# A change to a kernel

A Trainium2 kernel in raw Bass. Each change is traced through the code before it is run; then its result is given, and at the end why.

## The kernel

This version passes the check below. Parts that the changes do not touch are left out, as marked.

~~~python
from contextlib import ExitStack
import numpy as np
import concourse.bass as bass
from concourse import mybir
ALU = mybir.AluOpType
ACT = mybir.ActivationFunctionType
AX = mybir.AxisListType
F32 = mybir.dt.float32
F32R = mybir.dt.float32r
# ... lines 10 to 15 stand in the diff
NSEQ, SEQ = 4, 256
T = NSEQ * SEQ
NB = T // P
HALF = 512
NH = T // HALF
EPS = 1e-5
HEADS, GROUPS, HD = 16, 4, 16
KV = GROUPS * HD
HJ = HEADS // GROUPS
PAIRS = GROUPS // 2
QB = SEQ // P
NEXP, TOPK, INTER = 32, 4, 96
NCH, CINTER = 16, 128
SMALL = 0.05
NPAIR = NEXP // 2
OVER = T * TOPK // P - 1
TILES = NEXP + OVER
BOTH = 2 * (INTER + CINTER)
SHIFT = 2 * INTER
PW = SHIFT + BOTH
PAIR_W = KC * PW + 3 * D
OVER_W = KC * BOTH + 2 * D
PSLOTS, OSLOTS = 12, 16
XROW = D + 2 * NEXP
# ... lines 40 to 46 stand in the diff
SEGC = SEQ + 2 * PADC
SEGS = SEQ + 1
FI = 688
FB = [(m * P, min(P, FI - m * P)) for m in range((FI + P - 1) // P)]
LUT = 16
FM, UP = FB[-1][0], P // 2
BW = UP + FB[-1][1]
LUTW = KC * (2 * FM + BW) + len(FB) * D
LCH = 865
assert LUTK * LCH >= LUTW
START = 5
class Core:
    def __init__(self, nc, ctx):
        self.nc, self.ctx, self.used, self.at, self.size = nc, ctx, [], {}, {}
# ... lines 61 to 63 left out
    def counters(self, prefix, names, by):
        found = [self.sem(prefix + n) for n in names.split()]
# ... lines 66 to 74 left out
    def sb(self, ctx, name, shape, dt=F32):
        made = ctx.enter_context(self.nc.sbuf_tensor(name, shape, dt))
        self.size[made.name] = 4 * int(np.prod(shape[1:]))
        self.at[made.name] = self.nc.sbuf_base - self.size[made.name]
        return made
    def over(self, name, shape, under, dt=F32, skip=0):
        assert skip + np.prod(shape[1:]) * 4 <= self.size[under.name] and self.size[under.name] % 32 == 0
        return self.nc.alloc_sbuf_tensor_at(name, shape, dt, offset=self.at[under.name] + skip)
    def sb_twice(self, ctx, name, shape, over, over_shape):
# ... lines 84 to 86 left out
        return under, self.nc.alloc_sbuf_tensor_at(over, over_shape, F32R, offset=self.nc.sbuf_base - size)
# ... lines 88 to 91 left out
def keep_awake(e, g, bank, times):
    for _ in range(times):
        e.matmul(bank.rearrange("p (a q) -> p a q", q=P), g.ident[:, :],
                 g.ident[:, :].unsqueeze(1).broadcast_to([P, HALF // P, P]), start=True, stop=True)
def constants(c, g):
    nc = c.nc
    s_set, s_const = c.sem("s_set"), c.sem("s_const")
    with nc.Block() as block:
        @block.gpsimd
        def _(e):
            e.memset(g.ident[:, :], 0.0).then_inc(s_set, 1)
            e.iota(g.iota_l[:, :], [[1, LUT]], base=0, channel_multiplier=0,
# ... lines 104 to 106 left out
            e.affine_select(out=g.ident[:, :], in_=g.ident[:, :], compare_op=ALU.not_equal, fill=1.0,
                            base=0, pattern=[[-1, P]], channel_multiplier=1).then_inc(s_const, 1)
            e.wait_ge(s_const, 3)
def layernorm(c, g, name, src, feat, loads=None, beside=None, xn=None, table=None):
    nc = c.nc
    sem = lambda n: c.sem(f"{name}_{n}")
    s_stat, s_aggr, s_var, s_sd, s_r, s_xn, s_tp, s_ev = map(sem, "stat aggr var sd r xn tp ev".split())
    with ExitStack() as ctx:
        stats = c.sb(ctx, name + "_stats", [P, NB, 6])
        mv = c.sb(ctx, name + "_mv", [P, NB, 2])
        sm = c.sb(ctx, name + "_sm", [P, 5, NB])
        xn = c.sb(ctx, name + "_xn", [P, NB, D]) if xn is None else xn
        ps = c.ps(ctx, name + "_ps", [P, KC, T])
        var, sd, r, q = (sm[:, i, :] for i in range(4))
        with nc.Block() as block:
# ... lines 122 to 126 left out
            def _(e):
# ... lines 128 to 131 left out
                for n in range(NB):
                    e.wait_ge(s_stat, n + 1)
                    e.bn_aggr(mv[:, n, :], stats[:, n, :]).then_inc(s_aggr, 1)
                e.wait_ge(s_aggr, NB)
                e.tensor_scalar(var, mv[:, :, 1], EPS, None, ALU.add).then_inc(s_var, 1)
                e.wait_ge(s_sd, 1)
                e.reciprocal(r, sd).then_inc(s_r, 1)
                e.wait_ge(s_r, 1)
                e.tensor_tensor(q, r, r, ALU.mult).then_inc(s_r, 1)
                e.wait_ge(s_r, 2)
                e.tensor_tensor(q, q, var, ALU.mult).then_inc(s_r, 1)
                e.wait_ge(s_r, 3)
                e.tensor_scalar(q, q, -0.5, 1.5, ALU.mult, ALU.add).then_inc(s_r, 1)
                e.wait_ge(s_r, 4)
                e.tensor_tensor(r, r, q, ALU.mult).then_inc(s_r, 1)
                e.wait_ge(s_r, 5)
                for n in range(NB):
                    e.tensor_scalar(xn[:, n, :], src[:, n, :], mv[:, n, 0:1], r[:, n:n + 1],
                                    ALU.subtract, ALU.mult).then_inc(s_xn, 1)
                e.wait_ge(s_tp, NB * KC)
                e.tensor_copy(feat[:, 1, :], ps[:, 1, :]).then_inc(s_ev, 1)
            @block.scalar
            def _(e):
                e.wait_ge(s_var, 1)
                e.activation(sd, var, ACT.Sqrt).then_inc(s_sd, 1)
# ... lines 157 to 167 left out
def attention(c, g, wt, beside):
    nc = c.nc
    sem = c.sem
# ... lines 171 to 175 left out
    s_mx, s_pe, s_ri, s_x = c.counters("at_", "mx pe ri x", nc.vector)
    s_ex, s_oe, s_pa = c.counters("at_", "ex oe pa", nc.scalar)
# ... lines 178 to 180 left out
    with ExitStack() as ctx:
# ... lines 182 to 189 left out
        only = c.sb(ctx, "only", [P, 2])
# ... lines 191 to 199 left out
        sps = c.ps(ctx, "sps", [P, 2, GROUPS, SEQ])
# ... lines 201 to 205 left out
        FIRST = len(pieces) // NH
# ... lines 207 to 211 left out
        bank = [t % 4 if t < FIRST + 8 else 1 for t in range(len(pieces))]
# ... lines 213 to 235 left out
        with nc.Block() as block:
# ... lines 237 to 240 left out
            def _(e):
# ... lines 242 to 282 left out
                def step(b, i):
# ... lines 284 to 291 left out
            def _(e):
# ... lines 293 to 371 left out
                def step(b, i):
# ... lines 373 to 390 left out
            def _(e):
                def unpack(t):
                    what, at = pieces[t][0], BANKS[bank[t]]
# ... lines 394 to 408 left out
                e.scalar_tensor_tensor(kl[:, :], kps, wt.bkv[0:KV, 0:1], kh[:, :].bitcast(F32), ALU.add,
                                       ALU.subtract).then_inc(s_kl, 1)
                for i in range(KC):
                    e.wait_ge(s_qh, i + 1)
                    e.scalar_tensor_tensor(ql[:, i, :], qps[i], wt.bq[:, i:i + 1], qh[:, i, :].bitcast(F32), ALU.add,
                                           ALU.subtract).then_inc(s_ql, 1)
# ... lines 415 to 417 left out
                def maximum(n, u, s):
                    e.wait_ge(s_sc, START + n + 1)
                    e.tensor_reduce(mx[:, u, :], sps[:, u % 2, :, :], AX.X, ALU.max, negate=True).then_inc(s_mx, 1)
                def inverse(n, u, s):
                    e.wait_ge(s_ex, START + n + 1)
                    e.reciprocal(ri[:, u, :], rs[:, u, :]).then_inc(s_ri, 1)
                def copy_out(n, u, s):
                    e.wait_ge(s_pt, START + n + 1)
                    e.wait_ge(s_pv, START + n - 1)
                    kbs = slice(0, QB - u % 2)
                    e.tensor_copy(pT[:, u % 2, kbs, :, :], tps[:, kbs, :, :]).then_inc(s_pe, 1)
                def residual(q, qb):
                    e.wait_ge(s_op, START + q + 1)
                    xs = g.x[:, bass.ds(q, 1), :].rearrange("p a d -> p (a d)")
                    e.tensor_tensor(xs, mps[:, 0:D], xs, ALU.add).then_inc(s_x, 1)
                    e.wait_ge(s_x, START + q + 1)
                    e.bn_stats(g.stats[:, bass.ds(q, 1), :].rearrange("p a d -> p (a d)"), xs).then_inc(s_bn, 1)
                def step(b, i):
# ... lines 436 to 445 left out
                all_steps(e, step)
            @block.scalar
            def _(e):
                def unpack(t):
                    what, at = pieces[t][0], BANKS[bank[t]]
# ... lines 451 to 453 left out
                    if what == "k":
                        _, p, h = pieces[t]
                        for a in range(2):
                            i = e.activation(kk[:, p, a, half(h)], at, ACT.Copy, scale=only[:, a:a + 1])
                        i.then_inc(s_ea, 1)
                    elif what == "v":
                        e.activation(v[:, :, :], at.rearrange("p (n w) -> p n w", n=NB), ACT.Copy).then_inc(s_ea, 1)
                    else:
                        _, p, h, j = pieces[t]
                        e.activation(qs[:, p, j, half(h)], at, ACT.Copy).then_inc(s_ea, 1)
                e.preload_act_table_set("exp_and_others")
                e.wait_ge(s_k, 1)
                e.activation(kh[:, :], kps, ACT.Identity, bias=wt.bkv[0:KV, 0:1]).then_inc(s_kh, 1)
                e.wait_ge(s_kl, 1)
                e.activation(vT[KV:P, :], kvps[KV:P, :], ACT.Identity, bias=wt.bkv[KV:P, 0:1]).then_inc(s_v, 1)
                for i in range(KC):
                    e.wait_ge(s_q, i + 1)
                    e.activation(qh[:, i, :], qps[i], ACT.Identity, bias=wt.bq[:, i:i + 1]).then_inc(s_qh, 1)
# ... lines 472 to 474 left out
                def second_copy(n, u, s):
                    if u % 2:
                        e.wait_ge(s_pt, START + n + 1)
                        e.wait_ge(s_pv, START + n - 1)
                        e.activation(pT[:, u % 2, 1, :, :], tps[:, 1, :, :], ACT.Copy).then_inc(s_pa, 1)
                def exps(n, u, s):
                    e.wait_ge(s_mx, START + n + 1)
                    e.wait_ge(s_pt, START + n - (START - 1))
                    for gg in range(GROUPS):
                        a = e.activation(prob[:, u % NP, gg, :], sps[:, u % 2, gg, :], ACT.Exp,
                                         bias=mx[:, u, gg:gg + 1],
                                         accum_out=rs[:, u, gg:gg + 1])
                    a.then_inc(s_ex, 1)
                def heads_out(q, qb):
                    e.wait_ge(s_pv, START + (q + 1) * HJ)
                    e.wait_ge(s_op, START + q - 1)
                    e.activation(oT[:, qb, :, :].rearrange("p k t -> p (k t)"), ops[:, 0:HP * P],
                                 ACT.Copy).then_inc(s_oe, 1)
                def step(b, i):
# ... lines 494 to 496 left out
                        second_copy(*at)
                    if at := unit(b, i, SCORES):
                        exps(*at)
                    if at := block_end(b, i, VALUES):
                        heads_out(*at)
                all_steps(e, step)
HIGH = 3.0e38
ROWS_SKIP, W_SKIP = 68160, 8192
# ... lines 505 to 513 stand in the diff
    s_xs = sem("xs_out")
    s_wp2 = [sem(f"ex_wp{i}") for i in range(PSLOTS)]
    s_wo2 = [sem(f"ex_wo{i}") for i in range(OSLOTS)]
    XG = 6
    s_xg = [sem(f"ex_xg{i}") for i in range(XG)]
    s_sc = g.scattered
    s_pl = sem("sl_pl")
    s_z, lut_in, s_lf = sem("ex_z"), sem("ex_lut_in"), sem("ex_lf")
    s_tx, s_xc, s_gu, s_si, s_wm, s_ws, s_a, s_ta, s_ac, s_d, s_yc = map(
        sem, [f"ex_{n}" for n in "tx xc gu si wm ws a ta ac d yc".split()])
    s_eqt, s_leq, s_ad = sem("sl_eqt"), sem("lut_eq"), sem("lut_ad")
    wring = c.sb(ctx, "wring", [P, PSLOTS * PAIR_W])
    lt = c.sb(ctx, "lt", [P, 2, LCH + 3])
    eq = c.sb(ctx, "eq", [P, 4, LCH + 3], BF16)
    lut_i = c.over("lut_i", [P, LUTW], wring, I32, skip=4 * (PSLOTS - 8) * PAIR_W)
    lut_n = c.sb(ctx, "lut_n", [P, LUTK * LCH + 3], BF16)
    xnw = c.sb(ctx, "xnw", [P, NB, XROW])
    mv, sm = c.sb(ctx, "ln2_mv", [P, NB, 2]), c.sb(ctx, "ln2_sm", [P, 4, NB])
    var, sd, r, q = (sm[:, i, :] for i in range(4))
    taken = (PSLOTS - 5) * PAIR_W * 4
    def temporary(name, shape, dt=F32):
        nonlocal taken
        made = c.over(name, shape, wring, dt, skip=taken)
        taken += 4 * int(np.prod(shape[1:]))
        return made
    lg, rest = (temporary(n, [P, NB, NEXP + TOPK]) for n in ("lg", "rest"))
# ... lines 540 to 551 stand in the diff
    cnt = temporary("cnt", [P, NEXP, 7])
    nfl, ovb, dd = (temporary(n, [P, NEXP]) for n in ("nfl", "ovb", "dd"))
# ... lines 554 to 563 stand in the diff
    cmp = c.over("cmp", [P, OVER, NEXP], lt)
    li, ri = (c.sb(ctx, n, [P, TILES + 1], I32) for n in ("li", "yi"))
    iod = c.sb(ctx, "iod", [P, TOPK + TILES + 1])
    gw, mean, off = c.sb(ctx, "gw", [P, KC, D]), c.sb(ctx, "mean", [P, P]), c.sb(ctx, "off", [P, KC, P])
    xg = c.sb(ctx, "xg", [P, XG, XROW])
    xT = c.sb(ctx, "xT", [P, 2, D])
    si = c.sb(ctx, "si", [P, 2, INTER + CINTER])
    wm, ws = c.sb(ctx, "wm", [P, 2, 2, NEXP]), c.sb(ctx, "wsc", [P, 2, 2])
    a = c.over("a", [P, 2, 2, P], g.feat)
# ... lines 573 to 581 stand in the diff
    rows = [P, TOPK, NB // NH, D]
    g.rows_at, g.w_at = c.at[wring.name] + ROWS_SKIP, c.at[wring.name] + W_SKIP
    g.rows0 = c.over("rows_sum0", rows, wring, skip=ROWS_SKIP)
    g.wh = c.over("wh_in", [P, KC, 2 * DI], wring, F32R, skip=W_SKIP)
    g.wl = c.over("wl_in", [P, KC, 2 * DI], wring, F32R, skip=W_SKIP + 8 * KC * DI)
    win = c.over("win_raw", [P, KC, 2 * DI], wring, skip=4 * 4 * PAIR_W)
    def over_at(i):
        k = i % OSLOTS
        return 4 * PAIR_W + k * OVER_W if k < 11 else (k - 11) * OVER_W
# ... lines 591 to 611 left out
    def table_items(s):
        n, steps = LUT * LUTK, TILES - 3
# ... lines 614 to 617 left out
    def load_rows(e, parts):
        for i in range(TILES - YB, TILES):
            e.wait_ge(s_sc[i % YB], 16 * (i // YB + 1))
        for j in parts:
            e.dma_start(g.rows0[:, j, :, :], dram["ys"][j * ROWS:j * ROWS + HALF, :]
                        .rearrange("(n p) d -> p n d", p=P)).then_inc(g.rows_in[j], 16)
    with nc.Block() as block:
        @block.sync
        def _(e):
# ... lines 627 to 632 left out
            e.wait_ge(s_ri, 1)
# ... lines 634 to 641 left out
            for i in range(OVER):
# ... lines 643 to 647 left out
            e.wait_ge(s_d, WIN_FREE)
            e.dma_start(win[:, :, :], dram["fm_in_wT"].rearrange("(k p) n -> p k n", p=P)).then_inc(g.win_in, 16)
            load_rows(e, range(TOPK // 2))
        @block.scalar
        def _(e):
            e.wait_ge(s_var, 1)
            e.activation(sd, var, ACT.Sqrt).then_inc(s_sd, 1)
            e.preload_act_table_set("exp_and_others")
            for b in range(NB // 2):
# ... lines 657 to 665 stand in the diff
            for k in range(KC):
                e.activation(off[:, k, :], mean[:, :], ACT.Identity, scale=wt.ln[:, 1, k:k + 1]).then_inc(s_of, 1)
            e.wait_ge(s_sh, 1)
# ... lines 669 to 692 stand in the diff
                e.activation(lut_n[:, k * LCH:w], lut_i[:, k * LCH:w], ACT.Copy).then_inc(s_lf, 1)
            def copy_x(t):
                e.wait_ge(s_tx, t + 1)
                if t >= 2:
                    e.wait_ge(s_gu, t - 1)
                e.activation(xT[:, t % 2, :], xps[:, t % 2, 0:D], ACT.Copy).then_inc(s_xc, 1)
            def silu(t):
                e.wait_ge(s_gu, t + 1)
                if t >= 2:
                    e.wait_ge(s_a, t - 1)
                if second(t):
                    e.activation(si[:, t % 2, INTER:], gups[:, t % 2, 0:CINTER], ACT.Silu)
                    e.activation(si[:, t % 2, 0:INTER], gups[:, t % 2, BOTH - INTER:BOTH], ACT.Silu).then_inc(s_si, 1)
                else:
                    e.activation(si[:, t % 2, :], gups[:, t % 2, INTER:SHIFT + CINTER], ACT.Silu).then_inc(s_si, 1)
            def copy_a(t):
# ... lines 709 to 711 left out
                e.activation(aT[:, t % 2, :, :].rearrange("p k t -> p (k t)"), aps[:, t % 2, 0:2 * P],
                             ACT.Copy).then_inc(s_ac, 1)
            def copy_y(t):
# ... lines 715 to 717 left out
                e.activation(y[:, t % YB, :], yps[:, t % 2, 0:D], ACT.Copy).then_inc(s_yc, 1)
            copy_x(0)
            copy_x(1)
            for s in range(TILES + 2):
                if s < TILES:
                    silu(s)
                if 0 <= s - 1 < TILES:
                    copy_a(s - 1)
                if s + 2 < TILES:
# ... lines 727 to 729 left out
            load_rows(e, range(TOPK // 2, TOPK))
        @block.vector
        def _(e):
            for n in range(NB):
                e.bn_aggr(mv[:, n, :], g.stats[:, n, :]).then_inc(s_aggr, 1)
            e.wait_ge(s_aggr, NB)
            e.tensor_scalar(var, mv[:, :, 1], EPS, None, ALU.add).then_inc(s_var, 1)
            e.wait_ge(s_sd, 1)
            e.reciprocal(r, sd).then_inc(s_r, 1)
            e.wait_ge(s_r, 1)
            e.tensor_tensor(q, r, r, ALU.mult).then_inc(s_r, 1)
            e.wait_ge(s_r, 2)
            e.tensor_tensor(q, q, var, ALU.mult).then_inc(s_r, 1)
            e.wait_ge(s_r, 3)
            e.tensor_scalar(q, q, -0.5, 1.5, ALU.mult, ALU.add).then_inc(s_r, 1)
# ... lines 745 to 761 stand in the diff
            for n in range(NB):
                e.match_replace(rest[:, n, :], m8[:, n, :], lg[:, n, :], -HIGH).then_inc(s_mr, 1)
            e.wait_ge(s_mr, NB)
            e.tensor_scalar(mask2[:, :, :], rest[:, :, 0:NEXP], -HIGH, None, ALU.is_equal).then_inc(s_mk, 1)
            e.wait_ge(s_ex, 1)
            e.scalar_tensor_tensor(me[:, :, :], rest[:, :, 0:NEXP], -HIGH, xp[:, :, :], ALU.is_equal,
# ... lines 768 to 787 stand in the diff
            e.tensor_tensor_scan(ovend[:, :], ones[:, 0:NEXP], nfl[:, :], 0.0, ALU.mult, ALU.add).then_inc(s_sl, 1)
            e.wait_ge(s_sl, 3)
            e.tensor_tensor(ovb[:, :], ovend[:, :], nfl[:, :], ALU.subtract).then_inc(s_sl, 1)
            e.wait_ge(s_sl, 4)
            e.scalar_tensor_tensor(dd[:, :], ovb[:, :], float(P), e2[:, :], ALU.mult, ALU.add).then_inc(s_sl, 1)
            e.wait_ge(s_sl, 5)
            e.scalar_tensor_tensor(t1[:, :, :], rps[:, 0:NB, :], float(P), dd[:, :].unsqueeze(1)
                                   .broadcast_to([P, NB, NEXP]), ALU.is_ge, ALU.mult).then_inc(s_sl, 1)
            e.wait_ge(s_sl, 6)
            e.tensor_tensor(t1[:, :, :], rps[:, 0:NB, :], t1[:, :, :], ALU.add).then_inc(s_sl, 1)
            e.wait_ge(s_sl, 7)
            e.tensor_tensor(t2[:, :, :], t1[:, :, :], mask2[:, :, :], ALU.mult).then_inc(s_sl, 1)
            e.wait_ge(s_sl, 8)
            e.wait_ge(s_cc, 1)
            e.tensor_tensor(key[:, :, :], t2[:, :, :], e1m[:, :, :], ALU.add).then_inc(s_sl, 1)
            e.wait_ge(s_sl, 9)
            for n in range(NB):
                e.max(v8[:, n, :], key[:, n, :]).then_inc(s_sl, 1)
            e.wait_ge(s_sl, 17)
            e.tensor_scalar(slot[:, :, :], v8[:, :, 0:TOPK], 1.0, None, ALU.subtract).then_inc(s_sl, 1)
            e.wait_ge(s_sl, 18)
            e.tensor_scalar(slot[:, :, :], slot[:, :, :], P - 1, None, ALU.bitwise_and).then_inc(s_sl, 1)
            e.wait_ge(s_sl, 19)
            e.tensor_copy(lane[:, :, :], slot[:, :, :]).then_inc(s_sl, 1)
            e.wait_ge(s_sl, 20)
            e.scalar_tensor_tensor(tl[:, :, :], v8[:, :, 0:TOPK], 1.0, lane[:, :, :], ALU.subtract,
                                   ALU.subtract).then_inc(s_sl, 1)
            e.tensor_scalar(lneg[:, :, :], lane[:, :, :], -1.0, None, ALU.mult).then_inc(s_va, 1)
# ... lines 816 to 822 stand in the diff
                                tl[:, n, :].unsqueeze(2).broadcast_to(wide), ALU.is_equal).then_inc(s_eqt, 1)
            e.wait_ge(s_ls, 1)
# ... lines 825 to 833 stand in the diff
            e.scalar_tensor_tensor(spare[:, :], tsum[:, :], 0.0, iod[:, TOPK:], ALU.is_equal, ALU.mult).then_inc(s_ts, 1)
            e.wait_ge(s_ts, 3)
            e.wait_ge(s_li, 1)
            e.tensor_reduce(far[:, :], plane[:, :, :].rearrange("p j t -> p t j"), AX.X, ALU.add).then_inc(s_ts, 1)
            e.wait_ge(s_ts, 5)
            e.tensor_tensor(far[:, :], far[:, :], spare[:, :], ALU.add).then_inc(s_ts, 1)
            e.wait_ge(s_ts, 6)
            e.tensor_tensor(ri[:, :], far[:, :], li[:, :], ALU.add).then_inc(s_ri, 1)
            e.wait_ge(s_wp, 1)
            e.tensor_tensor(wt.w_out[:, :, :], gw[:, :, :], wps[:, 0:1, :].broadcast_to([P, KC, D]),
                            ALU.subtract).then_inc(s_wo, 1)
            e.scalar_tensor_tensor(wt.b_out[:, :], wps[:, 1, :], float(D), wt.b_out[:, :], ALU.mult,
                                   ALU.add).then_inc(s_wo, 1)
            e.tensor_tensor(cmp[:, :, :], ovend[:, :].unsqueeze(1).broadcast_to([P, OVER, NEXP]),
                            ioo[:, :].unsqueeze(2).broadcast_to([P, OVER, NEXP]), ALU.is_le).then_inc(s_ox, 1)
# ... lines 849 to 851 left out
            e.tensor_scalar(ovx[:, :], ovx[:, :], float(NEXP - 1), None, ALU.min).then_inc(s_ox, 1)
            e.wait_ge(s_ox, 3)
            e.tensor_copy(ovi[:, :], ovx[:, :]).then_inc(s_oi, 1)
            e.tensor_tensor(own[:, :, :], ioe[:, :].unsqueeze(1).broadcast_to([P, OVER, NEXP]),
                            ovx[:, :].unsqueeze(2).broadcast_to([P, OVER, NEXP]), ALU.is_equal).then_inc(s_eq, 1)
            def chosen(t):
# ... lines 858 to 863 left out
                e.tensor_tensor(wm[:, b, :, :], xg[:, t % XG, D:].rearrange("p (a e) -> p a e", a=2),
                                own[:, i, :].unsqueeze(1).broadcast_to([P, 2, NEXP]), ALU.mult).then_inc(s_wm, 1)
                e.wait_ge(s_wm, i + 1)
                e.tensor_reduce(ws[:, b, :], wm[:, b, :, :], AX.X, ALU.add).then_inc(s_ws, 1)
            def hidden(t):
# ... lines 869 to 881 left out
                e.scalar_tensor_tensor(a[:, b, 0, 0:INTER], gups[:, b, ul:ul + INTER], w1, si[:, b, 0:INTER],
                                       ALU.mult, ALU.mult)
                e.scalar_tensor_tensor(a[:, b, 1, :], gups[:, b, us:us + CINTER], w2, si[:, b, INTER:],
                                       ALU.mult, ALU.mult).then_inc(s_a, 1)
            def equal(m):
# ... lines 887 to 892 left out
                else:
# ... lines 894 to 896 left out
                    e.tensor_scalar(eq[:, n % 4, 0:LCH], part, float(l), None, ALU.is_equal).then_inc(s_leq, 1)
# ... lines 898 to 910 left out
            for s in range(TILES):
# ... lines 912 to 920 left out
            e.wait_ge(s_d, TILES)
            for p in WPARTS:
                e.tensor_copy(g.wh[:, :, p], win[:, :, p]).then_inc(g.s_wh, 1)
            for i, p in enumerate(WPARTS):
                e.wait_ge(g.s_wh, i + 1)
                e.tensor_tensor(g.wl[:, :, p], win[:, :, p], g.wh[:, :, p].bitcast(F32), ALU.subtract).then_inc(g.s_wl, 1)
        @block.gpsimd
        def _(e):
            small = dict(allow_small_or_imprecise_dtypes=True)
            e.memset(lg[:, :, NEXP:], HIGH).then_inc(s_pad, 1)
            e.memset(mean[:, :], 1.0 / D).then_inc(s_1d, 1)
            e.memset(ones[:, :], 1.0).then_inc(s_k1, 1)
            e.wait_ge(s_k1, 1)
            e.tensor_copy(ones2[:, :], ones[:, :]).then_inc(s_k1, 1)
            e.affine_select(out=iop[:, :], in_=ones[:, :], compare_op=ALU.is_gt, fill=0.0, base=0, pattern=[[1, P]],
                            channel_multiplier=-1).then_inc(s_k1, 1)
            e.wait_ge(s_k1, 3)
            e.tensor_copy(tri2[:, :], iop[:, :]).then_inc(s_k1, 1)
            e.wait_ge(s_k1, 4)
            e.iota(e1[:, :], [[P, NEXP]], base=1, channel_multiplier=0, **small).then_inc(s_k1, 1)
            e.iota(e2[:, :], [[-P, NEXP]], base=(NEXP - 1) * P, channel_multiplier=0, **small).then_inc(s_k1, 1)
            e.iota(ioh[:, :], [[P, 7]], base=P, channel_multiplier=0, **small).then_inc(s_k1, 1)
# ... lines 943 to 959 stand in the diff
                    e.wait_ge(s_a, t - XG + 1)
                e.indirect_dma_start(xg[:, t % XG, :], None, dram["xs"],
                                     bass.IndirectOffsetOnAxis(ap=li[:, t:t + 1], axis=0)).then_inc(s_xg[t % XG], 16)
            def scatter(t):
                e.wait_ge(s_yc, t + 1)
                if t == 0:
                    e.wait_ge(s_ri, 1)
                e.indirect_dma_start(dram["ys"], bass.IndirectOffsetOnAxis(ap=ri[:, t:t + 1], axis=0),
                                     y[:, t % YB, :], None).then_inc(s_sc[t % YB], 16)
            for t in range(XG):
                gather(t)
            for s in range(TILES + 3):
                if s + XG < TILES:
                    gather(s + XG)
                if 0 <= s - 3:
                    scatter(s - 3)
            e.memset(wm[:, 0, 0, 0:1], 0.0)
        @block.tensor
        def _(e):
# ... lines 979 to 1009 stand in the diff
            e.matmul(rps[:, 1:, :], ones2[:, :], mask2[:, 0, :].unsqueeze(1).broadcast_to([P, NB, NEXP]), start=True,
                     stop=False, skip_group_check=True)
            e.matmul(rps[:, 1:NB, :], tri2[:, :], mask2[:, 1:, :], start=False, stop=False, skip_group_check=True)
            for n in range(1, NB):
# ... lines 1014 to 1033 stand in the diff
                    e.wait_ge(s_xc, t - 1)
                for k in range(KC):
                    mm = e.transpose(xps[:, t % 2, k * P:(k + 1) * P], xg[:, t % XG, k * P:(k + 1) * P], g.ident[:, :])
                mm.then_inc(s_tx, 1)
            def gate_up(t):
                e.wait_ge(s_xc, t + 1)
                if t >= 2:
                    e.wait_ge(s_a, t - 1)
                    e.wait_ge(s_si, t - 1)
                wait_weights(e, t)
                both = weights(t)[0]
                for k in range(KC):
                    mm = e.matmul(gups[:, t % 2, 0:BOTH], xT[:, t % 2, k * P:(k + 1) * P], both[k], start=k == 0,
                                  stop=k == KC - 1)
                mm.then_inc(s_gu, 1)
            def turn_a(t):
# ... lines 1050 to 1052 left out
                for k in range(2):
                    mm = e.transpose(aps[:, t % 2, k * P:(k + 1) * P], a[:, t % 2, k, :], g.ident[:, :])
# ... lines 1055 to 1063 left out
            e.wait_ge(s_li, 1)
# ... lines 1065 to 1067 left out
            for s in range(TILES + 2):
                if s < TILES:
                    gate_up(s)
                if 0 <= s - 1 < TILES:
                    turn_a(s - 1)
                if s + 2 < TILES:
# ... lines 1074 to 1077 left out
NHS = HALF // SEQ
# ... lines 1079 to 1082 left out
BROWS, CROWS = 3, 5
# ... lines 1084 to 1089 left out
LPARTS = [slice(i * LUTW // 8, (i + 1) * LUTW // 8) for i in range(8)]
WPARTS = [slice(i * D, (i + 1) * D) for i in range(2 * DI // D)]
# ... lines 1092 to 1096 left out
class Side:
    def __init__(self, program):
        self.program, self.due = program, -1
    def advance(self, step):
        while self.due <= step:
# ... lines 1102 to 1136 left out
def dt_weights(e, dram, dr, sc):
    e.dma_start(sc.xp[:, :, :], dram[dr + "_xproj_wT"].rearrange("(k p) n -> p k n", p=P)).then_inc(sc.xp_in, 16)
    e.dma_start(sc.dtw[:, :], dram[dr + "_dt_wT"]).then_inc(sc.xp_in, 16)
def mamba(c, g, dram, wt, ws, acc, hh, hl, xn, sc, first_weights):
    nc = c.nc
    sem = lambda n: c.sem("mb_" + n)
    by_seq = lambda ap: ap.rearrange("p (b s) -> p b s", s=SEQ)
    s_ys = g.rows_in + [sem(f"ys{i}") for i in range(TOPK)]
    s_yx = [sem(f"yx{h}") for h in range(NH)]
    s_st, s_ag, s_va, s_sd, s_in1, s_xn, s_tp, s_ft = map(sem, "st ag va sd in1 xn tp ft".split())
    s_in, s_h, s_hh, s_hl, s_wp = map(sem, "in h hh hl wp".split())
    s_wh, s_wl = g.s_wh, g.s_wl
    s_pad, s_A, s_dg, s_res, s_lh, s_ll = map(sem, "pad A dg res lh ll".split())
# ... lines 1150 to 1155 left out
    s_rb, s_rc = ([sem(f"row_{n}{i}") for i in range(w)] for n, w in (("b", BROWS), ("c", CROWS)))
    s_dd, s_yt, s_yb = map(sem, "dd yt yb".split())
    s_da, s_ub, s_sc, s_hv, s_hp, s_av, s_ap, s_sk, s_g, s_om, s_oa = map(
        sem, "da ub sc hv hp av ap sk g om oa".split())
    xi, sz, dt, u, raw, e1 = sc.xi, sc.sz, sc.dt, sc.u, sc.raw, sc.e1
    RB, RC, uB, hS, hV, hP = sc.RB, sc.RC, sc.uB, sc.hS, sc.hV, sc.hP
    with ExitStack() as ctx:
# ... lines 1163 to 1172 left out
        HB = NB // NH
        mv, sm = c.sb(ctx, "ln3_mv", [P, NB, 2]), c.sb(ctx, "ln3_sm", [P, 4, NB])
# ... lines 1175 to 1196 left out
        def conv_tensor(e, k, m):
# ... lines 1198 to 1200 left out
            for t in range(PADC):
# ... lines 1202 to 1204 left out
                mm = e.matmul(S1[:, :], sc.dg[:, m, t, :], raw[:, m % 2, :, o:o + SEQ], start=False, stop=t == PADC - 1,
                              skip_group_check=True)
# ... lines 1207 to 1291 left out
        def sum_tensor(e, k, d):
            e.wait_ge(s_mx, DB * k + d + 1)
            e.wait_ge(s_ln, DB * k + d + 1)
            e.matmul(DTB[d][:, :], g.ident[:, :], u[:, d, :], start=False, stop=True,
                     skip_group_check=True).then_inc(s_dt, 1)
# ... lines 1297 to 1311 left out
        def last_out_tensor(e):
# ... lines 1313 to 1316 left out
            for m in range(KC):
                for q in range(2):
                    e.matmul(LB[m][:, :], sc.wo[:, q, m * P:(m + 1) * P], sz[:, k % 2, q, :], start=q == 0, stop=False,
                             skip_group_check=True)
# ... lines 1321 to 1387 left out
        def newest_tap(e, k, m):
# ... lines 1389 to 1392 left out
            e.activation(by_seq(S1[:, :]), raw[:, m % 2, :, PADC:PADC + SEQ], ACT.Identity, bias=w.cvb[:, m:m + 1],
                         scale=w.cvw[:, m, PADC:DCONV]).then_inc(s_nt, 1)
# ... lines 1395 to 1399 left out
        def skip(e, pair, b):
# ... lines 1401 to 1408 left out
            if pair == LASTPAIR:
                mm = e.matmul(ya[b][:, :], sc.dgd[:, d, :], xi[:, seg % 2, d, :], start=True, stop=False,
                              skip_group_check=True)
            else:
                for q in range(HALF // P):
                    at = slice(q * P, (q + 1) * P)
                    mm = e.matmul(ya[b][:, at], xi[:, seg % 2, d, at], sc.dgd[:, d, :], start=q == 0, stop=False,
                                  skip_group_check=True)
# ... lines 1417 to 1439 left out
        def diagonals(e, m):
            e.wait_ge(s_c, DB)
            for t in range(PADC):
                e.activation(sc.dg[:, m, t, :], g.ident[:, :], ACT.Identity,
                             scale=ws[1].cvw[:, m, t:t + 1]).then_inc(s_dg, 1)
# ... lines 1445 to 1703 left out
        with nc.Block() as block:
# ... lines 1705 to 1764 left out
            def _(e):
# ... lines 1766 to 1789 left out
                def take(m):
# ... lines 1791 to 1794 left out
                    e.activation(xi[:, 0, m, :], XB[m % 2][:, :], ACT.Identity, bias=ws[0].cvb[:, m:m + 1],
                                 scale=ws[0].cvw[:, m, PADC:DCONV]).then_inc(s_tap, 1)
# ... lines 1797 to 1824 left out
                for n in range(STEPS):
# ... lines 1826 to 1843 left out
                    e.activation(to[:, :, rest], by_seq(dt[:, d, :])[:, :, rest], ACT.Exp,
                                 scale=ws[seg // 2].A[:, d, r % DS:r % DS + 1]).then_inc(s_da, 2 if stays else 1)
# ... lines 1846 to 1850 left out
            def _(e):
# ... lines 1852 to 1859 left out
                def gate(pair, b):
# ... lines 1861 to 1885 left out
                def normal(h):
                    var, sd, r, q = (sm[:, i, h * HB:(h + 1) * HB] for i in range(4))
# ... lines 1888 to 2053 left out
def finish(c, g, out, wt, acc, lh, ll):
    nc = c.nc
    sem = lambda n: c.sem("fo_" + n)
    s_t, s_z, s_bs, s_ag, s_va, s_ln, s_r, s_nw, s_x, s_xn, s_tp, s_hi, s_lo = map(
        sem, "t z bs ag va ln r nw x xn tp hi lo".split())
    s_g, s_u, s_si, s_a, s_ah, s_al, s_y, s_xo, s_o = map(sem, "g u si a ah al y xo o".split())
    M, HB = len(FB), NB // NH
# ... lines 2061 to 2064 left out
    with ExitStack() as ctx:
        (gh, uh, bh, dh), (gl, ul, bl, dl) = views(lh), views(ll)
        xh, xl = (c.sb(ctx, n, [P, KC, T], F32R) for n in ("ff_xh", "ff_xl"))
        xn = c.sb(ctx, "ff_xn", [P, NB, D])
        st, mv = c.sb(ctx, "fo_st", [P, 2, NB, 6]), c.sb(ctx, "fo_mv", [P, 2, NB, 2])
# ... lines 2070 to 2287 left out
def build(nc, dram, out):
    with ExitStack() as ctx:
# ... lines 2290 to 2292 left out
        g.feat = c.sb(ctx, "feat", [P, KC, T])
        g.lutw = c.sb(ctx, "lutw", [P, LUTK * LCH])
        g.ident = c.sb(ctx, "ident", [P, P])
# ... lines 2296 to 2298 left out
        dram["xs"] = nc.dram_tensor("x_rows", (ROWS, XROW), F32, kind="Internal").ap()
        dram["ys"] = nc.dram_tensor("y_rows", (TOPK * ROWS, D), F32, kind="Internal").ap()
        dram["bc"] = nc.dram_tensor("bc_rows", (2 * DS, T), F32, kind="Internal").ap()
        wt = Shared()
        chunks = lambda name: dram[name].rearrange("(k p) n -> p k n", p=P)
        wt.gate, wt.w_in, wt.w_out = (c.sb(ctx, n, [P, KC, w]) for n, w in
                                      (("gate", NEXP), ("w_in", D), ("w_out", D)))
        wt.b_in, wt.b_out = c.sb(ctx, "b_in", [P, KC]), c.sb(ctx, "b_out", [P, D])
        wt.ln = c.sb(ctx, "ln_gb", [P, 2, KC])
# ... lines 2308 to 2312 left out
        wt.at_in, wt.late_in, wt.zero_in = c.kept("at_in"), c.kept("late_in"), c.kept("zero_in")
        at = ctx.enter_context(ExitStack())
        wt.wq, wt.wkv = (c.sb(at, n, [P, KC, w]) for n, w in (("wq", D), ("wkv", 2 * KV)))
        wt.wout = c.sb(at, "wout", [P, HJ // 2, D])
        wt.bq, wt.bkv, wt.bout = (c.sb(at, n, [P, w]) for n, w in (("bq", KC), ("bkv", 1), ("bout", D)))
# ... lines 2318 to 2352 left out
        with ExitStack() as mm:
# ... lines 2354 to 2392 left out
            xn = c.over("ln3_xn", [P, NB, D], sc.u)
            mamba(c, g, dram, wt, [wf, wb], acc, hh, hl, xn, sc, first_weights)
        finish(c, g, out, wt, acc, lh, ll)
def kernel(**inputs):
# ... lines 2397 to 2406 left out
    lg, lu, sg, su = (by_feature(f["L0_ffn_" + n]) for n in ("Wg", "Wu", "cWg", "cWu"))
    ld, sd = full_rows(f["L0_ffn_Wd"]), f["L0_ffn_cWd"]
# ... lines 2409 to 2416 left out
    gate, up = f["L1_ffn_gate_idx"], f["L1_ffn_up_idx"]
# ... lines 2418 to 2442 left out
    dram = {k[3:]: nc.dram_tensor(k, v.shape, mybir.dt.from_np(v.dtype), kind="ExternalInput").ap()
# ... lines 2444 to 2448 left out
~~~

## The check

Each version is built for the chip and then run in the instruction-level simulator with its race detector on. The run must end, and the outputs must be finite and agree with the reference within bounds. A version can fail by a data race, a semaphore race, a deadlock, NaN or inf, wrong values, a read of memory that it has not written, or a refusal by the build. The simulator fills memory that was never written with NaN and refuses most reads of bytes that still belong to an earlier tile. The race detector takes semaphore waits and drains, with what follows from them, as order. Queue order serves between TensorE's matmuls and transposes, except in the row-tile case below; on another engine it does not order a compute instruction's write after an earlier compute instruction's read, whatever the distance. It also counts as data races, when nothing orders them, two engines on one PSUM bank and 32-partition quadrant, reads included; two matmuls from different row tiles of one tiling mode into one bank and quadrant; and two Pool instructions in which different Q7 cores both read or both write the same 16 partitions, the cores being counted from each operand's start partition. A wait on an engine's compute instruction covers its earlier compute instructions. Most reads of SBUF or PSUM bytes last written under another tensor's name are refused, padding included.

## Change 1, to the kernel above

~~~diff
--- before.py
+++ after.py
@@ -10,6 +10,7 @@
 U32 = mybir.dt.uint32
 I32 = mybir.dt.int32
 BF16 = mybir.dt.bfloat16
+F16 = mybir.dt.float16
 P = 128
 D = 256
 KC = D // P
@@ -40,7 +41,8 @@
 ROWS = T + P
 YB = 4
 LUTK = 5
-BY_ACT = 2
+BY_POOL = 6
+BY_ACT = 1
 DI, DS, DCONV, DTR = 512, 16, 4, 128
 DB = DI // P
 PADC = DCONV - 1
@@ -505,9 +507,9 @@
 WIN_FREE = 50
 def experts(c, g, dram, wt, ctx):
     nc, sem = c.nc, c.sem
-    s_aggr, s_var, s_sd, s_r, s_xn, s_tp, s_ft = map(sem, [f"ln2_{n}" for n in "aggr var sd r xn tp ft".split()])
-    s_lt, s_lT, s_lg, s_pad, s_le, s_m8, s_mr, s_mk, s_sh, s_ex, s_me, s_sm, s_rc, s_cw, s_rk = map(
-        sem, [f"rt_{n}" for n in "lt lT lg pad le m8 mr mk sh ex me sm rc cw rk".split()])
+    s_aggr, s_var, s_sd, s_r, s_xn, s_xp, s_tp, s_ft = map(sem, [f"ln2_{n}" for n in "aggr var sd r xn xp tp ft".split()])
+    s_lg, s_pad, s_le, s_m8, s_mr, s_mk, s_sh, s_ex, s_me, s_sm, s_rc, s_cw, s_rk = map(
+        sem, [f"rt_{n}" for n in "lg pad le m8 mr mk sh ex me sm rc cw rk".split()])
     s_1d, s_gw, s_of, s_wp, s_wo, s_k1, s_cc = map(sem, [f"rt_{n}" for n in "1d gw of wp wo k1 cc".split()])
     s_sl, s_va = sem("sl_steps"), sem("sl_va")
     s_av, s_ap, s_bv, s_ls, s_ts, s_ri, s_li, s_ox, s_oi, s_eq = map(sem, [f"sl_{n}" for n in "av ap bv ls ts ri li ox oi eq".split()])
@@ -540,12 +542,12 @@
     m8, v8 = temporary("m8", [P, NB, 8]), temporary("v8", [P, NB, 8])
     xp, me, t1, t2, e1m, key = (temporary(n, [P, NB, NEXP]) for n in ("xp", "me", "t1", "t2", "e1m", "key"))
     rsm = temporary("rsm", [P, 2, NB])
-    lT = c.over("lgT", [NEXP, T], lt)
-    lane, lneg, tl = (temporary(n, [P, NB, TOPK]) for n in ("lane", "lneg", "tl"))
+    lane, tl = (temporary(n, [P, NB, TOPK], F16) for n in ("lane", "tl"))
+    lneg = temporary("lneg", [P, NB, TOPK])
     slot = temporary("slot", [P, NB, TOPK], I32)
-    place_of = temporary("place_of", [P, NB, TOPK, P], F32R)
-    at_tile = c.sb(ctx, "at_tile", [P, NB, TOPK, TILES + 1])
-    tile_of = temporary("tile_of", [P, NB, TOPK, TILES + 1], F32R)
+    place_of = temporary("place_of", [P, NB, TOPK, P], F16)
+    at_tile = c.sb(ctx, "at_tile", [P, NB, TOPK, TILES + 1], F16)
+    tile_of = temporary("tile_of", [P, NB, TOPK, TILES + 1], F16)
     plane = temporary("plane", [P, TOPK, TILES + 1])
     far, tsum, spare = (temporary(n, [P, TILES + 1]) for n in ("far", "tsum", "spare"))
     apart = c.over("apart", [P, TOPK, P], lt, skip=4 * T)
@@ -554,10 +556,11 @@
     ones, iop = (c.sb(ctx, n, [P, P]) for n in ("ones", "iop"))
     tri2, ones2 = (c.sb(ctx, n, [P, P], BF16) for n in ("tri2", "ones2"))
     mask2 = c.sb(ctx, "mask2", [P, NB, NEXP], BF16)
-    iot, ioe, ioo = c.sb(ctx, "iot", [P, TILES + 1]), c.sb(ctx, "ioe", [P, NEXP]), c.sb(ctx, "ioo", [P, OVER])
+    lanes16, iot = c.sb(ctx, "lanes16", [P, P], F16), c.sb(ctx, "iot", [P, TILES + 1], F16)
+    ioe, ioo = c.sb(ctx, "ioe", [P, NEXP]), c.sb(ctx, "ioo", [P, OVER])
     ioh = c.sb(ctx, "ioh", [P, 7])
     e1, e2 = c.sb(ctx, "e1c", [P, NEXP]), c.sb(ctx, "e2c", [P, NEXP])
-    tokm, lastrow = c.sb(ctx, "tokm", [P, NB]), c.sb(ctx, "lastrow", [P, 1])
+    tokm, tokp, lastrow = c.sb(ctx, "tokm", [P, NB]), c.sb(ctx, "tokp", [P, NB]), c.sb(ctx, "lastrow", [P, 1])
     ovend = c.sb(ctx, "ovend", [P, NEXP])
     ovx, ovi = c.sb(ctx, "ovx", [P, OVER]), c.sb(ctx, "ovi", [P, OVER], I32)
     own = c.sb(ctx, "own", [P, OVER, NEXP])
@@ -573,9 +576,9 @@
     aT = c.over("aT", [P, 2, 2, P], g.feat, skip=4 * 512)
     y = c.over("y", [P, YB, D], g.feat, skip=4 * 1024)
     xps, gups, aps, yps = (c.ps(ctx, n, [P, 2, HALF]) for n in ("xps", "gups", "aps", "yps"))
-    ltps = aps[0:NEXP, :, :]
-    lps = xps[:, 0, 0:NB * NEXP].rearrange("p (n e) -> p n e", n=NB)
+    lps = [bank[:, 0, 0:NB // NH * NEXP].rearrange("p (n e) -> p n e", e=NEXP) for bank in (xps, aps)]
     rps = xps[:, 1, 0:(NB + 1) * NEXP].rearrange("p (n e) -> p n e", e=NEXP)
+    xs_rows = dram["xs"][0:T, :].rearrange("(n p) d -> p n d", p=P)
     wps = yps[:, 0, :].rearrange("p (a d) -> p a d", a=2)
     sps = yps[:, 1, 0:TOPK * (TILES + 1)].rearrange("p (j t) -> p j t", j=TOPK)
     turned = [gups[:, 0, :], gups[:, 1, :], yps[:, 0, :], yps[:, 1, :]]
@@ -657,9 +660,10 @@
                 e.wait_ge(s_tp, b + 1)
                 e.activation(g.feat[:, :, 2 * b * P:(2 * b + 2) * P], turned[b].rearrange("p (k t) -> p k t", k=KC),
                              ACT.Copy).then_inc(s_ft, 1)
+            e.wait_ge(s_xn, BY_POOL)
+            e.wait_ge(s_xp, NB - BY_POOL)
+            e.dma_start(xs_rows[:, :, 0:D], xnw[:, :, 0:D]).then_inc(s_xs, 16)
             e.wait_ge(wt.late_in, wt.late_n)
-            e.wait_ge(s_lt, 1)
-            e.activation(lT[:, 0:HALF], ltps[:, 0, :], ACT.Copy).then_inc(s_lT, 1)
             for k in range(KC):
                 e.activation(gw[:, k, :], wt.w_out[:, k, :], ACT.Identity, scale=wt.ln[:, 0, k:k + 1]).then_inc(s_gw, 1)
             e.wait_ge(s_1d, 1)
@@ -669,24 +673,21 @@
             e.activation(xp[:, :, :], xp[:, :, :], ACT.Exp).then_inc(s_ex, 1)
             e.preload_act_table_set("silu_and_others")
             e.wait_ge(s_cw, 2)
-            e.dma_start(dram["xs"][0:T, :].rearrange("(n p) d -> p n d", p=P), xnw[:, :, :]).then_inc(s_xs, 16)
-            e.wait_ge(s_k1, 14)
+            e.dma_start(xs_rows[:, :, D:], xnw[:, :, D:]).then_inc(s_xs, 16)
+            e.wait_ge(s_k1, 16)
             e.wait_ge(s_va, 1)
-            def by_token(some):
-                for n in some:
-                    e.wait_ge(s_eqt, n + 1)
-                    e.activation(tile_of[:, n, :, :], at_tile[:, n, :, :], ACT.Identity,
-                                 scale=tokm[:, n:n + 1]).then_inc(s_bv, 1)
             for i, n in enumerate(range(NB - BY_ACT, NB)):
                 if i:
-                    by_token(range(NB // 2 - 1))
                     e.wait_ge(s_ap, 2 * TOPK * i)
                 for j in range(TOPK):
                     e.activation(apart[:, j, :], iop[:, :], ACT.Abs, bias=lneg[:, n, j:j + 1]).then_inc(s_ap, 1)
                 e.wait_ge(s_ap, 2 * TOPK * i + TOPK)
                 for j in range(TOPK):
-                    e.activation(place_of[:, n, j, :], apart[:, j, :], ACT.Relu, bias=1.0, scale=-1.0).then_inc(s_ap, 1)
-            by_token(range(NB // 2 - 1, NB))
+                    e.activation(place_of[:, n, j, :], apart[:, j, :], ACT.Relu, bias=tokp[:, n:n + 1],
+                                 scale=tokm[:, n:n + 1]).then_inc(s_ap, 1)
+            for n in range(NB - BY_ACT):
+                e.wait_ge(s_eqt, n + 1)
+                e.activation(tile_of[:, n, :, :], at_tile[:, n, :, :], ACT.Identity, scale=tokp[:, n:n + 1]).then_inc(s_bv, 1)
             e.wait_ge(lut_in, 16)
             for k in range(LUTK):
                 w = min((k + 1) * LCH, LUTW)
@@ -745,17 +746,17 @@
             e.wait_ge(s_r, 4)
             e.tensor_tensor(r, r, q, ALU.mult).then_inc(s_r, 1)
             e.wait_ge(s_r, 5)
-            for n in range(NB):
+            for n in range(BY_POOL):
                 e.tensor_scalar(xnw[:, n, 0:D], g.x[:, n, :], mv[:, n, 0:1], r[:, n:n + 1],
                                 ALU.subtract, ALU.mult).then_inc(s_xn, 1)
-            e.wait_ge(s_lt, 2)
-            e.tensor_copy(lT[:, HALF:], ltps[:, 1, :]).then_inc(s_lT, 1)
-            e.wait_ge(s_lg, 1)
             e.wait_ge(s_pad, 1)
-            e.tensor_copy(lg[:, :, 0:NEXP], lps).then_inc(s_le, 1)
-            e.wait_ge(s_le, 1)
-            for n in range(NB):
-                e.max(m8[:, n, :], lg[:, n, :]).then_inc(s_m8, 1)
+            for h in range(NH):
+                some = slice(h * NB // NH, (h + 1) * NB // NH)
+                e.wait_ge(s_lg, h + 1)
+                e.tensor_copy(lg[:, some, 0:NEXP], lps[h]).then_inc(s_le, 1)
+                e.wait_ge(s_le, h + 1)
+                for n in range(NB)[some]:
+                    e.max(m8[:, n, :], lg[:, n, :]).then_inc(s_m8, 1)
             e.wait_ge(s_m8, NB)
             e.tensor_tensor(xp[:, :, :], lg[:, :, 0:NEXP], m8[:, :, TOPK:TOPK + 1].broadcast_to([P, NB, NEXP]),
                             ALU.subtract).then_inc(s_sh, 1)
@@ -768,20 +769,12 @@
                                    ALU.mult).then_inc(s_me, 1)
             e.wait_ge(s_me, 1)
             e.tensor_reduce(rsm[:, 0, :], me[:, :, :], AX.X, ALU.add).then_inc(s_sm, 1)
-            e.wait_ge(s_sm, 1)
-            e.reciprocal(rsm[:, 1, :], rsm[:, 0, :]).then_inc(s_rc, 1)
-            e.wait_ge(s_rc, 1)
-            e.tensor_tensor(xnw[:, :, D:D + NEXP], me[:, :, :], rsm[:, 1, :].unsqueeze(2)
-                            .broadcast_to([P, NB, NEXP]), ALU.mult).then_inc(s_cw, 1)
-            e.wait_ge(s_cw, 1)
-            e.tensor_scalar(xnw[:, :, D + NEXP:], xnw[:, :, D:D + NEXP], SMALL, None, ALU.mult).then_inc(s_cw, 1)
-            e.wait_ge(s_k1, 14)
-            e.wait_ge(s_mk, 1)
-            e.tensor_tensor(e1m[:, :, :], mask2[:, :, :], e1[:, :].unsqueeze(1).broadcast_to([P, NB, NEXP]),
-                            ALU.mult).then_inc(s_cc, 1)
+            e.wait_ge(s_k1, 16)
             e.wait_ge(s_rk, 1)
             e.tensor_tensor(cnt[:, :, :], rps[:, NB, :].unsqueeze(2).broadcast_to([P, NEXP, 7]),
                             ioh[:, :].unsqueeze(1).broadcast_to([P, NEXP, 7]), ALU.is_gt).then_inc(s_sl, 1)
+            e.wait_ge(s_sm, 1)
+            e.reciprocal(rsm[:, 1, :], rsm[:, 0, :]).then_inc(s_rc, 1)
             e.wait_ge(s_sl, 1)
             e.tensor_reduce(nfl[:, :], cnt[:, :, :], AX.X, ALU.add).then_inc(s_sl, 1)
             e.wait_ge(s_sl, 2)
@@ -816,7 +809,7 @@
             e.wait_ge(s_sl, 21)
             for n in range(NB):
                 if n < NB - BY_ACT:
-                    e.tensor_tensor(place_of[:, n, :, :], iop[:, :].unsqueeze(1).broadcast_to([P, TOPK, P]),
+                    e.tensor_tensor(place_of[:, n, :, :], lanes16[:, :].unsqueeze(1).broadcast_to([P, TOPK, P]),
                                     lane[:, n, :].unsqueeze(2).broadcast_to([P, TOPK, P]), ALU.is_equal).then_inc(s_av, 1)
                 wide = [P, TOPK, TILES + 1]
                 e.tensor_tensor(at_tile[:, n, :, :], iot[:, :].unsqueeze(1).broadcast_to(wide),
@@ -825,9 +818,9 @@
             e.tensor_reduce(tsum[:, :], sps.rearrange("p j t -> p t j"), AX.X, ALU.add).then_inc(s_ts, 1)
             e.wait_ge(s_ts, 1)
             e.tensor_scalar(far[:, :], tsum[:, :], 0.0, lastrow[:, 0:1], ALU.is_equal, ALU.mult).then_inc(s_ts, 1)
-            e.tensor_scalar(plane[:, :, :], sps, 0.0, None, ALU.is_lt).then_inc(s_pl, 1)
+            e.tensor_scalar(plane[:, :, :], sps, 0.0, None, ALU.is_gt).then_inc(s_pl, 1)
             e.wait_ge(s_ts, 2)
-            e.scalar_tensor_tensor(li[:, :], tsum[:, :], float(T), far[:, :], ALU.add, ALU.add).then_inc(s_li, 1)
+            e.scalar_tensor_tensor(li[:, :], far[:, :], float(T), tsum[:, :], ALU.add, ALU.subtract).then_inc(s_li, 1)
             e.wait_ge(s_pl, 1)
             e.tensor_tensor(plane[:, :, :], plane[:, :, :], iod[:, 0:TOPK].unsqueeze(2).broadcast_to([P, TOPK, TILES + 1]),
                             ALU.mult).then_inc(s_ts, 1)
@@ -943,17 +936,31 @@
             e.iota(iop[:, :], [[1, P]], base=0, channel_multiplier=0, **small).then_inc(s_k1, 1)
             e.iota(iot[:, :], [[P, TILES + 1]], base=0, channel_multiplier=0, **small).then_inc(s_k1, 1)
             e.iota(tokm[:, :], [[P, NB]], base=-T, channel_multiplier=1, **small).then_inc(s_k1, 1)
+            e.iota(tokp[:, :], [[-P, NB]], base=T, channel_multiplier=-1, **small).then_inc(s_k1, 1)
+            e.iota(lanes16[:, :], [[1, P]], base=0, channel_multiplier=0, **small).then_inc(s_k1, 1)
             e.iota(iod[:, :], [[0, (TOPK + TILES + 1) // YB], [ROWS, YB]], base=0, channel_multiplier=0, **small).then_inc(s_k1, 1)
             e.iota(lastrow[:, :], [[1, 1]], base=0, channel_multiplier=1, **small).then_inc(s_k1, 1)
             e.iota(ioo[:, :], [[1, OVER]], base=0, channel_multiplier=0, **small).then_inc(s_k1, 1)
             e.iota(ioe[:, :], [[1, NEXP]], base=0, channel_multiplier=0, **small).then_inc(s_k1, 1)
             e.memset(lut_n[:, LUTW:], 0.0).then_inc(s_z, 1)
-            e.wait_ge(s_ft, NB // 2)
-            e.wait_ge(s_lg, 1)
+            e.wait_ge(s_r, 5)
+            for n in range(BY_POOL, NB):
+                e.tensor_scalar(xnw[:, n, 0:D], g.x[:, n, :], mv[:, n, 0:1], r[:, n:n + 1],
+                                ALU.subtract, ALU.mult).then_inc(s_xp, 1)
+            e.wait_ge(s_lg, NH)
             for b in range(2):
                 e.memset(a[:, b, 0, INTER:], 0.0).then_inc(s_z, 1)
+            e.wait_ge(s_mk, 1)
+            e.wait_ge(s_k1, 16)
+            e.tensor_tensor(e1m[:, :, :], mask2[:, :, :], e1[:, :].unsqueeze(1).broadcast_to([P, NB, NEXP]),
+                            ALU.mult).then_inc(s_cc, 1)
+            e.wait_ge(s_rc, 1)
+            e.tensor_tensor(xnw[:, :, D:D + NEXP], me[:, :, :], rsm[:, 1, :].unsqueeze(2)
+                            .broadcast_to([P, NB, NEXP]), ALU.mult).then_inc(s_cw, 1)
+            e.wait_ge(s_cw, 1)
+            e.tensor_scalar(xnw[:, :, D + NEXP:], xnw[:, :, D:D + NEXP], SMALL, None, ALU.mult).then_inc(s_cw, 1)
             e.wait_ge(s_li, 1)
-            e.wait_ge(s_xs, 16)
+            e.wait_ge(s_xs, 32)
             e.wait_ge(wt.zero_in, wt.zero_n)
             def gather(t):
                 if t >= XG:
@@ -979,31 +986,20 @@
             keep_awake(e, g, aps[:, 1, :], 3)
             for b in range(NB // 2):
                 for n in range(2 * b, 2 * b + 2):
-                    e.wait_ge(s_xn, n + 1)
+                    e.wait_ge(s_xn, n + 1) if n < BY_POOL else e.wait_ge(s_xp, n - BY_POOL + 1)
                     for k in range(KC):
                         o = k * 2 * P + n % 2 * P
                         mm = e.transpose(turned[b][:, o:o + P], xnw[:, n, k * P:(k + 1) * P], g.ident[:, :])
                 mm.then_inc(s_tp, 1)
             e.wait_ge(wt.late_in, wt.late_n)
-            for h in range(NH):
-                e.wait_ge(s_ft, NB // 4 * (h + 1))
+            for n in range(NB):
+                e.wait_ge(s_ft, n // 2 + 1)
                 for k in range(KC):
-                    mm = e.matmul(ltps[:, h, :], wt.gate[:, k, :], g.feat[:, k, h * HALF:(h + 1) * HALF], start=k == 0,
-                                  stop=k == KC - 1)
-                mm.then_inc(s_lt, 1)
-            for n in range(NB):
-                if n % (NB // NH) == 0:
-                    e.wait_ge(s_lT, NH)
-                mm = e.transpose(lps[:, n, :], lT[:, n * P:(n + 1) * P], g.ident[0:NEXP, 0:NEXP])
-            mm.then_inc(s_lg, 1)
-            e.wait_ge(s_gw, KC)
-            e.wait_ge(s_1d, 1)
-            for k in range(KC):
-                e.matmul(wps[:, 0, :], mean[:, :], gw[:, k, :], start=k == 0, stop=k == KC - 1)
-            e.wait_ge(s_of, KC)
-            for k in range(KC):
-                mm = e.matmul(wps[:, 1, :], off[:, k, :], wt.w_out[:, k, :], start=k == 0, stop=k == KC - 1)
-            mm.then_inc(s_wp, 1)
+                    mm = e.matmul(lps[n // (NB // NH)][:, n % (NB // NH), :], g.feat[:, k, n * P:(n + 1) * P], wt.gate[:, k, :], start=k == 0,
+                                  stop=k == KC - 1, skip_group_check=True)
+                if n % (NB // NH) == NB // NH - 1:
+                    mm.then_inc(s_lg, 1)
+            keep_awake(e, g, aps[:, 1, :], 1)
             e.wait_ge(s_k1, 4)
             e.wait_ge(s_mk, 1)
             e.matmul(rps[:, 0, :], tri2[:, :], mask2[:, 0, :], start=True, stop=False, skip_group_check=True)
@@ -1014,20 +1010,33 @@
                 mm = e.matmul(rps[:, n + 1:, :], ones2[:, :], mask2[:, n, :].unsqueeze(1).broadcast_to([P, NB - n, NEXP]),
                               start=False, stop=n == NB - 1, skip_group_check=True)
             mm.then_inc(s_rk, 1)
-            keep_awake(e, g, gups[:, 1, :], 2)
-            e.wait_ge(s_sl, 9)
-            keep_awake(e, g, gups[:, 1, :], 2)
+            e.wait_ge(s_gw, KC)
+            e.wait_ge(s_1d, 1)
+            for k in range(KC):
+                e.matmul(wps[:, 0, :], mean[:, :], gw[:, k, :], start=k == 0, stop=k == KC - 1)
+            e.wait_ge(s_of, KC)
+            for k in range(KC):
+                mm = e.matmul(wps[:, 1, :], off[:, k, :], wt.w_out[:, k, :], start=k == 0, stop=k == KC - 1)
+            mm.then_inc(s_wp, 1)
+            for step in (3, 6, 9, 13):
+                e.wait_ge(s_sl, step)
+                keep_awake(e, g, gups[:, 1, :], 1)
             for n in range(NB):
                 if n < NB - BY_ACT:
                     e.wait_ge(s_av, n + 1)
                 else:
                     e.wait_ge(s_ap, 2 * TOPK * (n - NB + BY_ACT + 1))
-                e.wait_ge(s_bv, n + 1)
+                e.wait_ge(s_bv, n + 1) if n < NB - BY_ACT else e.wait_ge(s_eqt, n + 1)
+                tiles = tile_of if n < NB - BY_ACT else at_tile
                 for j in range(TOPK):
-                    mm = e.matmul(sps[:, j, :], place_of[:, n, j, :], tile_of[:, n, j, :], start=n + j == 0,
+                    mm = e.matmul(sps[:, j, :], place_of[:, n, j, :], tiles[:, n, j, :], start=n + j == 0,
                                   stop=n == NB - 1 and j == TOPK - 1, skip_group_check=True)
             mm.then_inc(s_ls, 1)
-            keep_awake(e, g, gups[:, 1, :], 4)
+            keep_awake(e, g, gups[:, 1, :], 2)
+            e.wait_ge(s_li, 1)
+            keep_awake(e, g, gups[:, 1, :], 1)
+            e.wait_ge(s_ri, 1)
+            keep_awake(e, g, gups[:, 1, :], 1)
             def turn_x(t):
                 wait_rows(e, t)
                 if t >= 2:
~~~

### Trace

**Step 1. The hunks in order.**
- Constants: adds `F16` and `BY_POOL = 6`, and sets `BY_ACT = 1`.
- Semaphores: adds `s_xp`; drops `s_lt` and `s_lT`.
- Buffers: `lT` goes. `lane`, `tl`, `place_of`, `at_tile`, `tile_of` and `iot` become F16. `lanes16` and `tokp` are new.
- PSUM: `lps` becomes two views, xps bank 0 and aps bank 0.
- ACT: an early DMA of xnw columns 0:D and a second of D:. `place_of` for n=7 uses `tokp`/`tokm`, and `tile_of` covers n=0..6.
- Vector: six normalised blocks, a split `lg` copy, e1m and the xnw weights moved away, comparisons against `lanes16`, and flipped signs for plane and li.
- Pool: two more iotas, blocks 6 and 7, e1m, the xnw weights, and a wait on `s_xs` 32.
- TensorE: direct logits, `wps` moved after `rps`, more `keep_awake`, and `at_tile` used for n=7.

**Step 2. Names and counts.** The first map gives eight names to eight targets, and the second gives thirteen to thirteen. On `s_k1`: ones 1, ones2 2, affine_select 3, tri2 4, e1 5, e2 6, ioh 7, iop 8, iot 9, tokm 10, tokp 11, lanes16 12, iod 13, lastrow 14, ioo 15, ioe 16. Both `wait_ge(s_k1, 16)` readers therefore cover everything.

**Step 3. Space and overlay.** `temporary` advances `taken` by four bytes per element whatever the dtype, so F16 tiles leave gaps and never overlap. `at_tile` shrinks from 8192 to 4096 bytes, while lanes16 adds 256 and tokp a few. `self.at` would be wrong for an F16 tile, but nothing is laid over at_tile, lanes16 or iot. `lut_i` holds 4320 words, 17280 bytes from slot 4 (8192 bytes each), and ends before slot 7, where the temporaries start.

**Step 4. Do the F16 values stay exact?** TILES = 63, so iot runs 0..8064 in steps of 128; 8064 is 63·128, which an 11-bit significand holds. Lanes are 0..127. `tl` is a multiple of 128. `tokp = 1024 - 128n - p` lies in 1..1024. All are exact. `lneg` stays F32, as does the `apart` work.

**Step 5. Sign algebra.** For n<7, place_of is 0/1 and tile_of is at_tile·tokp, giving T - token. For n=7, `Relu(tokm*apart + tokp)` is tokp at apart 0, 0 at apart 1 and clipped to zero beyond. It multiplies the 0/1 `at_tile`, again giving T - token. That is at least 1 for token 1023, so `is_gt` 0.0 marks every filled slot. li is (far + T) - tsum: token when filled (far 0), and T + p when empty. All li indices stay under ROWS = 1152.

**Step 6. Logits in PSUM.** For each n, k=0 has start and k=1 accumulates. The start for n=1 clears the bits of the whole bank, but n=0 is already complete and its data stays. Output [128,32] has lhsT feat [128,128] and rhs gate [128,32], with tokens on partitions, as `lg` needs. n=3 increments s_lg to 1 and n=7 to 2. While Vector copies xps bank 0 for h=0, TensorE writes aps bank 0. While it copies aps bank 0, TensorE uses aps bank 1. Is any bank shared at one time? The next writers of those two banks are turn_x and turn_a, which follow TensorE's wait on s_li, and Vector raises that after s_le 2.

**Step 7. feat and the removed s_ft wait.** TensorE for n waits `s_ft, n // 2 + 1`: 1 for n=0, 3 for n=4, 4 for n=7. ACT wrote exactly those columns. Pool's memset of `a`, laid over feat, now waits only for s_lg 2. That covers TensorE's earlier reads and, through TensorE's wait on s_ft 4, ACT's writes.

**Step 8. Pool normalisation.** `wait_ge(s_r, 5)` follows the last write of r, and Vector had waited for s_aggr before that, so mv is covered too. Pool touches SBUF only, and every operand starts at partition 0. TensorE waits s_xp 1 for n=6 and 2 for n=7. Vector writes n=0..5, so the blocks are disjoint.

**Step 9. The two row DMAs.** The first waits s_xn 6 and s_xp 2 and reads columns 0:D. Pool then writes columns D:, so the bytes are disjoint. The second waits s_cw 2. Both increment s_xs, and the printed wait is for the full 32, which no partial completion can meet. An intermediate count would be ambiguous, as the Trainium skill's DMA page says of shared semaphores; the total is not.

**Step 10. The moved e1m and weights.** Pool waits s_mk before mask2 and s_rc before me and rsm; Vector had waited for s_me and s_sm by then. Vector lost its own s_mk wait, yet t2 reads mask2. Its `wait_ge(s_rk, 1)` follows TensorE matmuls that waited s_mk, which restores the order. key waits s_cc. Are Pool's reads of me done before wring is refilled behind s_ri? ACT waits s_cw 2 before its s_ap increments. TensorE waits s_ap 8 before s_ls, and Vector needs s_ls before s_ri. The chain holds. Sync's other waits are left out.

**Step 11. Placement loop.** ACT has only i=0, n=7: four Abs bring s_ap to 4 and four Relu to 8. TensorE waits 2·4·(7-8+1+1) = 8. For n=0 it waits s_av 1 and s_bv 1, for n=6 both at 7, and for n=7 s_eqt 8. Vector increments s_eqt eight times, so every count is reached. Both matmul operands are F16. Only n=j=0 starts the bank, and the other j columns find their bits clear and overwrite, then accumulate. Each filled slot has one nonzero term.

**Step 12. Cycles.** Vector needs s_rk, which needs s_mk and s_k1. Pool's e1m needs s_mk, which Vector has already raised. The rc wait follows cc on Pool, and Vector raises rc before it waits for cc. `wps` needs gw and off from ACT; those need late_in, s_1d and the early DMA's waits, none of which needs wps. TensorE's waits on s_sl 3, 6, 9 and 13 sit below the total of 21, and the Vector steps that reach them need nothing later from TensorE. s_ri is raised before Vector's s_wp wait, and TensorE has issued wps by then.

**Step 13. keep_awake and wps banks.** gups bank 1 and yps bank 0 held turned[1] and turned[2]. ACT finished reading them before s_ft 4, for which TensorE has waited. sps sits in yps bank 1, apart from gups, while Vector reads it.

**Step 14. Weighing.** No fault was met. The riskiest new access is Pool's reading of me and rsm and its writing of the xnw tail beside the DMA, closed by `e.wait_ge(s_rc, 1)` and the disjoint columns. What remains is an unseen wait in the left-out lines or a builder rule on F16 iota. The forecast is a pass.

Verdict before the run: it passes the check (chance of passing: 85 in 100).

### Result

The version passed the check. It also gave the right result on a Trainium2 chip.

## Why change 1 passed

A near version failed with a data race:

~~~text
PsumBankConflict: PSUM bank conflict (core 0): DVE READ(xps) and the earlier PE WRITE(xps) both use PSUM bank 0, partitions 0-31, and nothing orders them: the earlier instruction is PE instruction #703 and engine DVE is only synchronized with PE instructions through #695.
Prior Instruction I-4371 :  PE Matmult out=[dt.float32@xps_set+224:[[1024, 128], [1, 32]]] in=[dt.float32@gate_set+32:[[64, 128], [1, 32]], dt.float32@feat_set+1920:[[2048, 128], [1, 128]]] start_tensor_calc=False stop_tensor_calc=True tile_size=(128, 128) tile_position=(0, 0)  update:S[rt_lg]++1
[cut]
~~~

From that version to this one:

~~~diff
--- before.py
+++ after.py
@@ -577,5 +577,5 @@
     y = c.over("y", [P, YB, D], g.feat, skip=4 * 1024)
     xps, gups, aps, yps = (c.ps(ctx, n, [P, 2, HALF]) for n in ("xps", "gups", "aps", "yps"))
-    lps = xps[:, 0, 0:NB * NEXP].rearrange("p (n e) -> p n e", n=NB)
+    lps = [bank[:, 0, 0:NB // NH * NEXP].rearrange("p (n e) -> p n e", e=NEXP) for bank in (xps, aps)]
     rps = xps[:, 1, 0:(NB + 1) * NEXP].rearrange("p (n e) -> p n e", e=NEXP)
     xs_rows = dram["xs"][0:T, :].rearrange("(n p) d -> p n d", p=P)
@@ -754,5 +754,5 @@
                 some = slice(h * NB // NH, (h + 1) * NB // NH)
                 e.wait_ge(s_lg, h + 1)
-                e.tensor_copy(lg[:, some, 0:NEXP], lps[:, some, :]).then_inc(s_le, 1)
+                e.tensor_copy(lg[:, some, 0:NEXP], lps[h]).then_inc(s_le, 1)
                 e.wait_ge(s_le, h + 1)
                 for n in range(NB)[some]:
@@ -996,5 +996,5 @@
                 e.wait_ge(s_ft, n // 2 + 1)
                 for k in range(KC):
-                    mm = e.matmul(lps[:, n, :], g.feat[:, k, n * P:(n + 1) * P], wt.gate[:, k, :], start=k == 0,
+                    mm = e.matmul(lps[n // (NB // NH)][:, n % (NB // NH), :], g.feat[:, k, n * P:(n + 1) * P], wt.gate[:, k, :], start=k == 0,
                                   stop=k == KC - 1, skip_group_check=True)
                 if n % (NB // NH) == NB // NH - 1:
~~~

The easiest place to break is the split logits copy. With `NH` = 2, Vector waits `e.wait_ge(s_lg, h + 1)`. At h=0 it reads four blocks, while TensorE may still be writing n=4 to 7, eight matmuls. Those writes go elsewhere only because `lps` is a list over `for bank in (xps, aps)`: h=0 lives in bank 0 of `xps`, h=1 in bank 0 of `aps`. The h=1 copy follows `s_lg` 2, and TensorE's next work uses `aps` bank 1, `xps` bank 1 and `yps`.

The near version kept all eight blocks in `xps[:, 0, 0:NB * NEXP]`. Its message names a DVE read of `xps` and PE #703, with Vector synchronised only through #695. The difference is the eight matmuls of n=4 to 7. Output offset 224 is 7·32 and feat offset 1920 is 1024 + 7·128, so #703 is n=7, k=1. Its columns differ from those of the h=0 copy; the shared bank and quadrant are what conflict.

The deciding rule is stated by the message and by the Trainium skill's PSUM page: two engines must not use one bank and 32-partition quadrant at once, disjoint columns included. That page measures wrong reads and error 1004 for such an overlap. The near version on a chip: not run.

The trace in hindsight. The forecast was right. Step 6 decided it: it placed the h=0 copy in xps bank 0 and the n=4 to 7 matmuls in aps bank 0, and asked whether a bank was shared. Step 14 ranked Pool's access to `me` and the `xnw` tail as riskiest, though the near version broke at the banks. Recounted, one detail is false: step 2 says "Both" for the `wait_ge(s_k1, 16)` readers, but three engines have that wait, ACT, Vector and Pool; all three cover the sixteen increments, so nothing turns on it. The recount covers 16 increments of `s_k1`, 4320 words in `lut_i`, 8064 = 63·128, and `s_ap` reaching 8. The pass settles two doubts left open: that the build accepts F16 iota output, and that no wait in the left-out lines breaks the new order. Step 10 left Sync's other waits unseen.

To carry over. When one wait for a whole PSUM result is split so that an engine reads the first part while TensorE writes the rest, check that the parts lie in different banks or quadrants; disjoint columns of one bank are not enough.
